# A change to a kernel

A Trainium2 kernel in raw Bass. Each change is traced through the code before it is run; then its result is given, and at the end why.

## The inputs

From the reference program:

~~~python
kernel_name = 'mk_xattn_ffn_d1_seqx_r8_c3f5f6'
~~~

The reference program's inputs, by name, type and shape:

~~~text
x: float32 [4, 512, 128]
ctx_1024: float32 [4, 77, 128]
mask_BxS2_bf0: bool [4, 77]
L0_xattn_Wq: float32 [128, 128]
L0_xattn_bq: float32 [128]
L0_xattn_Wk: float32 [128, 128]
L0_xattn_bk: float32 [128]
L0_xattn_Wv: float32 [128, 128]
L0_xattn_bv: float32 [128]
L0_xattn_Wo: float32 [128, 128]
L0_xattn_bo: float32 [128]
L0_ffn_w_r1: float32 [128, 32]
L0_ffn_b_r1: float32 [32]
L0_ffn_w_r2: float32 [32, 8]
L0_ffn_b_r2: float32 [8]
L0_ffn_w_h1: float32 [128, 32]
L0_ffn_b_h1: float32 [32]
L0_ffn_w_h2: float32 [32, 1]
L0_ffn_b_h2: float32 [1]
L0_ffn_expert_w1: float32 [8, 256, 64]
L0_ffn_expert_b1: float32 [8, 64]
L0_ffn_expert_w2: float32 [8, 64, 384]
L0_ffn_expert_b2: float32 [8, 384]
L0_ffn_w_s1: float32 [256, 64]
L0_ffn_b_s1: float32 [64]
L0_ffn_w_s2: float32 [64, 384]
L0_ffn_b_s2: float32 [384]
L0_ffn_shared_weight: float32 []
L0_ffn_w_f1: float32 [128, 256]
L0_ffn_b_f1: float32 [256]
L0_ffn_w_f2: float32 [256, 128]
L0_ffn_b_f2: float32 [128]
L0_ffn_integration_weight: float32 [128]
L0_ffn_mu: float32 [128]
~~~

## The kernel

This version passes the check below. Parts that the changes do not touch are left out, as marked.

~~~python
from contextlib import ExitStack
import numpy as np
import concourse.bass as bass
from concourse import mybir
F32 = mybir.dt.float32
F32R = mybir.dt.float32r
BF16 = mybir.dt.bfloat16
U32 = mybir.dt.uint32
U8 = mybir.dt.uint8
ACT = mybir.ActivationFunctionType
ALU = mybir.AluOpType
AX_X = mybir.AxisListType.X
P = 128
B, S, D = 4, 512, 128
KL = 77
NH, DH = 16, 8
NG = 4
NS = 4
ROWS = 32
ONE_ROW = 3 * DH
MAX_ROW = ONE_ROW + 1
NT = S // P
E, H = 8, 64
NK = E * H // P
NB = B
ONE_UNIT = H
LAST = 2 * NB - 1
NEG = -float(2 ** 100)
EPS = 1e-5
# ... lines 30 to 37 stand in the diff
def shape_constants():
    c = np.zeros((P, C_END), np.float32)
# ... lines 40 to 51 left out
PLACES = {
    "ln1": ((None, None, -42.12, None), 0), "ln1r": ((None, -34.38, None, None), 0),
# ... lines 54 to 61 stand in the diff
    "vput": ((None, None, None, -8), 0), "lgx": ((None, None, 29.75, 33.39), 0), "bc": ((34.03, 34.63, 35.42, None), 1.21),
}
SETUP = {
# ... lines 65 to 68 left out
    "kput": ((None, -30.295, None, None), 0.01), "kproj": ((-34.86, -30.31, -30.84, None), 0.01),
    "vproj": ((-17.39, None, -16.97, None), 0), "setup2": ((None, 0.78, 1.31, None), 0),
# ... lines 71 to 88 stand in the diff
    ("mix", 2): (None, None, 25.07, None), ("tail", 0): (30.7, 31.76, None, None),
    ("tail", 1): (36.41, 34.46, 40.81, None), ("fin", 0): (46.94, None, 49.93, None),
# ... lines 91 to 103 stand in the diff
    for table, batches in ((PLACES, B), (SETUP, 1)):
        for stage, (at, pitch) in table.items():
            if at[e] is not None:
                placed += [(at[e] + NH * b + pitch * k + PAIRED.get(stage, (0, 0))[k % 2], (stage, b, k))
                           for b in range(batches) for k in range(STAGE_COUNT.get(stage, 1))]
    placed += [(at[e], key) for key, at in FIRST_FFN.items() if at[e] is not None]
# ... lines 110 to 116 stand in the diff
    return order + [key for at, key in placed]
def act_steps(stage, i, k):
    if stage == "tail":
# ... lines 120 to 149 stand in the diff
    width = (part.stop - part.start) // NT
    return [slice(part.start + width * i, part.start + width * (i + 1)) for i in range(NT)]
# ... lines 152 to 155 left out
        self.before, self.steps = {}, steps
        for stage in order:
            self.before[stage] = total
            total += steps(*stage)
    def __call__(self, stage, b, k=0, i=None):
# ... lines 161 to 163 left out
    for stage, b, k in order:
# ... lines 165 to 170 left out
        elif stage in ("cols", "vecs", "ctxT", "kproj", "vproj", "xT", "q", "mT", "S", "o", "x2T", "r1", "lg", "bc"):
# ... lines 172 to 174 left out
        for key in keys:
# ... lines 176 to 180 left out
def xattn_moe_kernel(nc, x, ctx, mask, Wq, bq, Wk, bk, Wv, bv, Wo, bo, w_r1, b_r1, w_r2, b_r2, w_h1, b_h1,
# ... lines 182 to 185 left out
    act_at, dve_at = Done(order["act"], act_steps), Done(order["dve"], dve_steps)
    pool_at = Done(order["pool"], pool_steps, POOL_CLEARS + 1)
    with ExitStack() as stack:
        def sb(name, shape, dt=F32):
            return stack.enter_context(nc.sbuf_tensor(name, shape, dt))
        def sem(name):
            return stack.enter_context(nc.semaphore(name))
        cst = sb("cst", [P, C_END])
        ident = cst[:, C_IDENT:C_IDENT + P]
        ident_bf = sb("ident_bf", [P, P], BF16)
        ones = sb("ones", [P, P])
# ... lines 197 to 203 left out
        xnT = sb("xnT", [P, 2, S])
        taken = sb("taken", [P, 2, S], F32R)
        qs = sb("qs", [P, 2, NG, S], F32R)
        KB = sb("KB", [P, B, NG, NS, KL], F32R)
        VO = sb("VO", [P, 2, NS, NG, 2, ROWS])
        values = sb("values", [KL, B, D])
        ctx_tok = sb("ctx_tok", [P, B, D])
# ... lines 211 to 232 stand in the diff
        hr = sb("hr", [P, S // NT])
        logits = sb("logits", [P, NT, E])
# ... lines 235 to 241 left out
        vec_rows = sb("vec_rows", [V_END, P])
        cols = sb("cols", [P, V_END])
# ... lines 244 to 251 left out
        b2_s = sb("b2_s", [P, 3 * D], BF16)
# ... lines 253 to 256 left out
        wh2_sb = sb("wh2_sb", [P, NT, P])
        xT = sb("xT", [P, NB, S])
        Wb = sb("Wb", [P, 2, NB, S])
        Ib = sb("Ib", [P, 2, NB, S], BF16)
        OH = sb("OH", [P, 2, NB, S], BF16)
        hid = sb("hid", [P, NK + 1, S])
        w2_in = hid[:].rearrange("p j s -> p (j s)")[:, 0:(NK + 1) * 3 * D].rearrange("p (j o) -> p j o", o=3 * D)
        masked = sb("masked", [P, NK, S])
# ... lines 265 to 267 left out
        shared_hi = sb("shared_hi", [P, S], F32R)
        keys_split = Wb[:].rearrange("p u b s -> p (u b s)")[:, 0:2 * B * KL].rearrange("p (i b k) -> p i b k", i=2, b=B)
        mask_hi = qs[:].rearrange("p u g s -> p (u g) s")
        mask_lo = KB[:].rearrange("p b g j k -> p (b g j k)")[:, 0:2 * NK * S].rearrange("p (u s) -> p u s", s=S)
        shared_lo = taken[:, 0, :]
        vT = VO[:].rearrange("p u j g h r -> p (u j g h r)").rearrange("p (b n) -> p b n", b=B)
# ... lines 274 to 284 stand in the diff
        G = bank[0:3]
        ST = bank[3:6]
        PV = bank[6:8]
        CT = [[bank[3], bank[4], bank[5]], [bank[6], bank[7], bank[2]]]
        const_in, vec_in, attw_in, ctx_in, proj_in, ffnw_in = (
            sem(n) for n in ("const_in", "vec_in", "attw_in", "ctx_in", "proj_in", "ffnw_in"))
        x_in = [sem(f"x_in{b}") for b in range(B)]
        out_done = sem("out_done")
        max_in = sem("max_in")
        act_done, dve_done, pool_done = sem("act_done"), sem("dve_done"), sem("pool_done")
# ... lines 295 to 301 stand in the diff
            return [0, 2, 1] if (s, k) == (LAST, 2) else [0, 1, 2][:chunks(s)] if k < 2 else [1, 2, 0] if s >= NB else [1, 0]
        def chunk_no(s, k, q):
            if k == 2 and q < chunks(s):
                q = chunk_order(s, k).index(q)
            return sum(3 * chunks(i) for i in range(s)) + k * chunks(s) + q
# ... lines 307 to 320 left out
        before = {}
        for key, (i, n) in jobs.items():
# ... lines 323 to 326 left out
        def await_product(eng, key):
            i, n = jobs[key]
            eng.wait_ge(bank_full[i], n + 1)
            return G[i]
        @block.sync
        def _(sp):
            def load(dst, src, signal):
                with nc.allow_non_contiguous_dma(reason="small parameters"):
                    sp.dma_start(dst, src).then_inc(signal, 16)
# ... lines 336 to 342 left out
            load(qk_rows[0:NG], bq.rearrange("(j g d) -> g j d", j=NS, g=NG), attw_in)
            load(qk_rows[NG:2 * NG], bk.rearrange("(j g d) -> g j d", j=NS, g=NG), attw_in)
# ... lines 345 to 352 stand in the diff
            sp.wait_ge(pool_done, 4)
            load(vec_rows[V_B1:V_B1 + 4, :], e_b1.rearrange("(k e) h -> k (e h)", e=2), vec_in)
# ... lines 355 to 387 left out
            for b in range(B):
                cut = parts(NB + b)
                for h, part in enumerate(cut):
                    sp.wait_ge(dve_done, dve_at("fin", NB + b, 0, h + 1))
                    tiles = slice(part.start // P, part.stop // P)
                    sp.dma_start(out[b].rearrange("(t p) d -> p t d", p=P)[:, tiles], x_tok[:, b, tiles]).then_inc(out_done, 16)
            sp.wait_ge(out_done, 16 * sum(len(parts(NB + b)) for b in range(B)))
        @block.gpsimd
        def _(pool):
            n = [0]
            def step(ins):
                ins.then_inc(pool_done, 1)
                n[0] += 1
# ... lines 401 to 407 stand in the diff
                pool.wait_ge(const_in, 16)
                step(pool.tensor_copy(ident_bf[:], ident))
            clears()
            for stage, b, k in order["pool"]:
                if stage == "w1split":
                    pool.wait_ge(ffnw_in, 16 * N_FFN)
# ... lines 414 to 465 stand in the diff
                    step(pool.tensor_tensor(x_tok[:, b], x_tok[:, b], bo_row[:].unsqueeze(1).to_broadcast([P, NT, D]), ALU.add))
                elif stage == "lgx":
                    pool.wait_ge(dve_done, dve_at("lgx", b))
                    if b > 0:
                        pool.wait_ge(act_done, act_at("bc", b - 1, 3))
# ... lines 471 to 477 left out
        def _(pe):
            def open_bank(key):
                if key in before:
                    pe.wait_ge(*read_by(before[key]))
                return G[jobs[key][0]]
            def full(key, last):
                last.then_inc(bank_full[jobs[key][0]], 1)
            def ffn_stage(stage, s, k):
                c, second = s % NB, s >= NB
# ... lines 487 to 497 stand in the diff
                        full((stage, s, j), last)
                elif stage == "w2":
                    n = 3 * s + k
# ... lines 501 to 518 stand in the diff
                        if k > 0:
                            pe.matmul(t[:], lhsT=b2_s[:, o:o + D], rhs=OH[:, k - 1, c, :], start=True, stop=False)
# ... lines 521 to 532 stand in the diff
                    for h, part in enumerate(parts(s)):
                        pe.wait_ge(dve_done, dve_at("mix", s, 2) - len(parts(s)) + h + 1)
                        t = open_bank(("h1", s, h))
                        for i, quarter in enumerate(quarters(part)):
                            last = pe.matmul(t[ROWS * i:ROWS * (i + 1), folded(part)], lhsT=wh1_sb[:], rhs=xnext[:, quarter], start=True, stop=True)
# ... lines 538 to 541 left out
                elif stage == "tail":
                    for h, part in enumerate(parts(s)):
                        t = open_bank(("h2", s, h))
                        pe.wait_ge(act_done, act_at("tail", s, 0, 3 * h + 1))
                        for i, quarter in enumerate(quarters(part)):
                            last = pe.matmul(t[:, quarter], lhsT=wh2_sb[:, i], rhs=hh[:, folded(part)], start=True, stop=True)
# ... lines 548 to 560 left out
            for stage, b, k in order["pe"]:
# ... lines 562 to 603 left out
                elif stage == "mT":
                    pe.wait_ge(dve_done, dve_at("S", b, NG * NT - 1))
                    for i in range(NT):
                        last = pe.transpose(t[:, i * P:(i + 1) * P], m_tok[:, b % 2, i, :], ident)
                    full((stage, b, k), last)
                elif stage == "sc":
                    g, j, n = k // NS, k % NS, b * NH + k
                    if k == 0:
                        pe.wait_ge(max_in, 16 * NS * (b + 1))
                    if n >= 3:
                        pe.wait_ge(act_done, act_at("exp", (n - 3) // NH, (n - 3) % NH))
# ... lines 615 to 633 stand in the diff
                    for i in range(NT):
                        last = pe.transpose(t[:, i * P:(i + 1) * P], xn[:, 1, i, :], ident)
                    full((stage, b, k), last)
                elif stage == "r1":
                    if b == 0:
                        pe.wait_ge(ffnw_in, 16 * N_FFN)
                    pe.wait_ge(act_done, act_at("x2T", b))
                    for i in range(NT):
                        last = pe.matmul(t[ROWS * i:ROWS * (i + 1), 0:P], lhsT=w_r1_sb[:], rhs=xT[:, b, i * P:(i + 1) * P], start=True, stop=True)
# ... lines 643 to 646 left out
                elif stage == "bc":
                    pe.wait_ge(pool_done, pool_at("lgx", b, 0, k + 1))
                    if k % 2 == 0:
                        last = pe.matmul(t[:], lhsT=ones[:], rhs=diag_w[:, k // 2], start=True, stop=True)
                    else:
                        last = pe.matmul(t[:], lhsT=ones_bf[:], rhs=diag_i[:, k // 2], start=True, stop=True)
# ... lines 653 to 656 left out
        def _(act):
            n = [0]
            def step(ins):
                ins.then_inc(act_done, 1)
                n[0] += 1
                if n[0] > 1:
                    act.wait_ge(act_done, n[0] - 1)
            def settle():
                act.wait_ge(act_done, n[0])
# ... lines 666 to 670 left out
            def functions(chosen):
# ... lines 672 to 678 stand in the diff
                if stage in needs:
                    functions(needs[stage])
                if stage == "ln1r":
                    act.wait_ge(dve_done, dve_at("ln1", b))
                    rstd(0)
                elif stage == "cols":
                    t = await_product(act, (stage, b, k))
# ... lines 686 to 709 left out
                elif stage == "kput":
                    act.wait_ge(dve_done, dve_at("kproj", 0, k, 1))
                    act.wait_ge(pool_done, KEYS_CLEARED)
# ... lines 713 to 715 left out
                elif stage == "xT":
                    t = await_product(act, (stage, b, k))
                    if b >= 2:
# ... lines 719 to 729 stand in the diff
                        act.wait_ge(scores_full, NH * (b - 1))
                    step(act.activation(mT[:, b % 2, :], t[:], ACT.Copy, scale=-1.0))
# ... lines 732 to 742 stand in the diff
                elif stage == "x2T":
                    t = await_product(act, (stage, b, k))
                    step(act.activation(xT[:, b, :], t[:], ACT.Copy))
                elif stage == "r1":
                    t = await_product(act, (stage, b, k))
                    if b > 0:
                        act.wait_ge(dve_done, dve_at("lg", b - 1, 0, 1))
# ... lines 750 to 753 left out
                elif stage == "bc":
                    t = await_product(act, (stage, b, k))
                    step(act.activation((Wb if k % 2 == 0 else Ib)[:, k // 2, b, :], t[:], ACT.Copy))
                elif stage == "halves":
                    s, c = b, b % NB
                    if s == 0:
                        act.wait_ge(scores_full, B * NH)
                        act.wait_ge(dve_done, dve_at("q", B - 1, NG - 1))
                    else:
# ... lines 763 to 776 stand in the diff
                        t = await_product(act, (stage, s, j))
                        rows = slice(0, P if j < NK else H)
                        step(act.activation(hid[rows, j, :], t[rows, :], ACT.Gelu, bias=cols[rows, V_B1 + j:V_B1 + j + 1]))
                elif stage == "tail" and k == 0:
                    s = b
                    if s > 0:
                        await_product(act, ("f2", s - 1, 0))
                    for h, part in enumerate(parts(s)):
                        t = await_product(act, ("h1", s, h))
# ... lines 786 to 789 left out
                elif stage == "tail":
                    s = b
                    if s > 0:
                        act.wait_ge(dve_done, dve_at("tail", s - 1, 1))
                    for h, part in enumerate(parts(s)):
                        t = await_product(act, ("h2", s, h))
                        step(act.activation(th[:, part], t[:, part], ACT.Tanh, bias=half[:, 0:1], scale=0.5))
                        t = await_product(act, ("f2", s, h))
                        step(act.activation(rf[:, part], t[:, part], ACT.Identity, bias=cols[:, V_BF2:V_BF2 + 1]))
                elif stage == "gt":
# ... lines 800 to 807 stand in the diff
                        act.wait_ge(stream_full, chunk_no(s, k, 1) + 1)
# ... lines 809 to 811 left out
                    act.wait_ge(stream_full, chunk_no(s, k, 1) + 1)
                    step(act.activation(st_g[u], CT[u][1][:], ACT.Tanh, scale=0.5))
                    if s >= NB:
                        act.wait_ge(stream_full, chunk_no(s, k, 2) + 1)
                        step(act.activation(st_a[u], CT[u][2][:], ACT.Tanh, scale=0.5))
                elif stage == "sp":
                    u = (3 * b + k) % 2
# ... lines 819 to 826 stand in the diff
                    step(act.activation(st_b[u], CT[u][0][:], ACT.Softplus))
# ... lines 828 to 830 left out
        def _(dve):
            n = [0]
            def step(ins):
                ins.then_inc(dve_done, 1)
                n[0] += 1
                if n[0] > 1:
                    dve.wait_ge(dve_done, n[0] - 1)
            def settle():
                dve.wait_ge(dve_done, n[0])
# ... lines 840 to 860 left out
            for stage, b, k in order["dve"]:
# ... lines 862 to 930 left out
                elif stage == "S":
                    g, i = k // NT, k % NT
                    if b >= 2 and k == 0:
                        await_product(dve, ("mT", b - 2, 0))
                    elif k == 0:
                        dve.wait_ge(pool_done, POOL_CLEARS)
# ... lines 937 to 952 stand in the diff
                    step(dve.tensor_tensor(x_tok[:, b].rearrange("p t d -> p (t d)"), t[:], x_tok[:, b].rearrange("p t d -> p (t d)"), ALU.add))
                    settle()
                    row_stats(1, x_tok[:, b])
                elif stage == "o2x":
                    dve.wait_ge(act_done, act_at("o2r", b))
                    if b > 0:
                        await_product(dve, ("x2T", b - 1, 0))
# ... lines 960 to 996 left out
                elif stage == "bc" and k % 2:
                    dve.wait_ge(act_done, act_at("bc", b, k))
                    step(dve.tensor_scalar(OH[:, k // 2, b, :], Ib[:, k // 2, b, :], cst[:, C_ONEHOT:C_ONEHOT + 1], None, ALU.is_equal))
# ... lines 1000 to 1026 stand in the diff
                    gate, beta, alpha = st_g[u], st_b[u], st_a[u]
                    w = None if k == 0 else Wb[:, k - 1, c, :]
                    sw = half[:, 2:3]
                    if k == 0:
                        dve.wait_ge(act_done, act_at("sp", s, k))
# ... lines 1032 to 1042 left out
                    elif not second:
                        dve.wait_ge(act_done, act_at("sp", s, k))
                        step(dve.tensor_tensor(beta, beta, w, ALU.mult))
# ... lines 1046 to 1053 stand in the diff
                            step(dve.scalar_tensor_tensor(acc_g, acc_g, DT / 2, nerr, ALU.mult, ALU.mult))
                            settle()
                            step(dve.tensor_tensor(xnext, acc_g, xT[:, c, :], ALU.add))
                    elif (s, k) == (LAST, 2):
                        v, known = vT[:, c, :], acc_a
                        dve.wait_ge(act_done, act_at("sp", s, k))
# ... lines 1060 to 1062 left out
                        settle()
                        step(dve.tensor_tensor(alpha, alpha, beta, ALU.add))
# ... lines 1065 to 1071 stand in the diff
                        for h, part in enumerate(parts(s)):
                            dve.wait_ge(act_done, act_at("gt", s, k, h + 2))
# ... lines 1074 to 1077 left out
                    else:
                        dve.wait_ge(act_done, act_at("sp", s, k))
                        dve.wait_ge(act_done, act_at("gt", s, k))
                        step(dve.scalar_tensor_tensor(gate, gate, 1.0, w, ALU.add, ALU.mult))
# ... lines 1082 to 1089 stand in the diff
                            step(dve.scalar_tensor_tensor(acc_g, acc_g, DT / 2, nerr, ALU.mult, ALU.mult))
                            step(dve.tensor_tensor(acc_a, acc_a, xT[:, c, :], ALU.add))
# ... lines 1092 to 1133 left out
~~~

## The check

Each version is built for the chip and then run in the instruction-level simulator with its race detector on. The run must end, and the outputs must be finite and agree with the reference within bounds. A version can fail by a data race, a semaphore race, a deadlock, NaN or inf, wrong values, a read of memory that it has not written, or a refusal by the build. The simulator fills memory that was never written with NaN and refuses most reads of bytes that still belong to an earlier tile.

## Change 1, to the kernel above

~~~diff
--- before.py
+++ after.py
@@ -30,8 +30,9 @@
 DT = 0.1
 EXP_LN, GELU_TANH, SOFTPLUS = 6, 10, 24
 G_BANKS = 3
-MASK_ROUNDED = (3, 5, 7, 8)
-POOL_CLEARS = 9
+PT_TILES = 2 * NS
+MASK_ORDER = (("m", 0), ("m", 1), ("h", 0), ("m", 2), ("h", 1), ("l", 0), ("m", 3), ("h", 2), ("l", 1), ("h", 3), ("l", 2), ("l", 3))
+POOL_CLEARS = 8
 KEYS_CLEARED = 5
 C_IDENT, C_EXPERT, C_ONEHOT, C_LO_Q, C_LO_K, C_SPLIT1, C_SPLIT2, C_RANK, C_END = 0, 128, 132, 133, 134, 135, 136, 137, 145
 V_B1, V_BS1, V_BF1, V_BF2, V_MU, V_IW, V_BH1, V_BR1, V_END = 0, 4, 5, 7, 8, 9, 10, 11, 16
@@ -54,8 +55,8 @@
     "ln1x": ((None, None, -35.42, None), 0), "xbo": ((None, None, None, -36.23), 0),
     "xT": ((-31.17, -30.28, None, None), 0), "q": ((-29.46, -28.18, -28.27, None), 3.43),
     "S": ((-18.44, None, -18.04, None), 0.75), "mT": ((-5.54, -4.58, None, None), 0),
-    "sc": ((-1.83, None, None, None), 1), "exp": ((None, 0, None, None), 1), "pv": ((1.57, None, None, None), 1),
-    "ev": ((None, 15.7, 16.99, None), 0), "norm": ((None, None, 17.18, None), 0),
+    "sc": ((-1.83, None, None, None), 1), "exp": ((None, 0, None, None), 1), "pv": ((4.6, None, None, None), 4),
+    "ev": ((None, 17.2, None, None), 0), "norm": ((None, None, 17.5, None), 0),
     "o": ((19.11, None, 20.07, None), 0), "o2r": ((None, 20.0, None, None), 0), "o2x": ((None, None, 22.19, None), 0),
     "x2T": ((24.03, 25.17, None, None), 0), "r1": ((25.21, 26.09, None, None), 0),
     "lg": ((27.34, None, 27.87, None), 0), "lge": ((None, 29.66, None, None), 0),
@@ -71,18 +72,15 @@
     "w2split": ((None, None, None, -3.1), 0), "w1split": ((None, None, None, 8.32), 0),
 }
 FIRST_FFN = {
-    ("halves", 0, 0): (None, 60.85, None, 61.72), ("round", 0, 0): (None, None, 74.12, None),
-    ("low", 0, 0): (None, None, None, 71.88), ("low", 0, 2): (None, None, None, 75.4),
+    ("halves", 0, 0): (None, 60.85, 61.72, None), ("round", 0, 0): (None, None, 74.12, None),
     ("w1", 0, 0): (64.57, 65.2, None, None), ("mask", 0, 0): (None, None, 70.48, None),
     ("mask", 0, 1): (None, None, 80.85, None), ("w2", 0, 0): (76.04, None, None, None),
 }
 STEP = 24
 FFN_PLACES = {
-    ("halves", 0): (None, -23.08, None, -22.08), ("w1", 0): (-17.13, -16.13, None, None),
+    ("halves", 0): (None, -23.08, -22.08, None), ("w1", 0): (-17.13, -16.13, None, None),
     ("mask", 0): (None, None, -12.64, None), ("mask", 1): (None, None, 6.07, None),
-    ("round", 0): (None, None, -9.58, None), ("low", 0): (None, None, None, -6.88),
-    ("low", 2): (None, None, None, -6.88), ("low", 1): (None, None, None, 2.82),
-    ("add", 1): (None, None, None, 19.32), ("w2", 0): (1.2, None, None, None), ("w2", 1): (2.24, None, None, None),
+    ("round", 0): (None, None, -9.58, None), ("w2", 0): (1.2, None, None, None), ("w2", 1): (2.24, None, None, None),
     ("w2", 2): (17.18, None, None, None), ("sp", 0): (None, 2.8, None, None), ("sp", 1): (None, 9.03, None, None),
     ("sp", 2): (None, 20.25, None, None), ("gt", 0): (None, 7.4, None, None), ("gt", 1): (None, 7.67, None, None),
     ("gt", 2): (None, 13.65, None, None), ("mix", 0): (None, None, 7.98, None), ("mix", 1): (None, None, 15.38, None),
@@ -91,13 +89,13 @@
 }
 TAIL = (("h1", "f1a", "f1b"), ("h2", "f2"))
 LAST_FFN = {
-    ("known", 7, 0): (None, None, None, 192.22), ("sp", 7, 2): (None, 183.61, None, None),
+    ("sp", 7, 2): (None, 183.61, None, None),
     ("gt", 7, 2): (None, 195.38, None, None), ("mix", 7, 2): (None, None, 194.55, None),
     ("fin", 6, 0): (198.24, None, 194.99, None),
 }
 ENGINES = ("pe", "act", "dve", "pool")
-PAIRED = {"sc": (0, -0.9), "pv": (0.4, -0.5)}
-STAGE_COUNT = {"q": NG, "S": NG * NT, "sc": NH, "exp": NH, "pv": NH, "bc": 4, "kproj": NG, "kput": NG}
+PAIRED = {"sc": (0, -0.9)}
+STAGE_COUNT = {"q": NG, "S": NG * NT, "sc": NH, "exp": NH, "pv": NG, "bc": 4, "kproj": NG, "kput": NG}
 def engine_order(engine):
     e = ENGINES.index(engine)
     placed = []
@@ -110,7 +108,6 @@
     placed.sort(key=lambda item: item[0])
     order = [key for at, key in placed]
     placed = [(STEP * s + at[e], (stage, s, k)) for (stage, k), at in FFN_PLACES.items() if at[e] is not None for s in range(2 * NB)]
-    placed += [(at[e], ("known", LAST, 0)) for key, at in LAST_FFN.items() if key[0] == "known" and at[e] is not None]
     placed = [(LAST_FFN[key][e] if key in LAST_FFN else at, key) for at, key in placed]
     placed = [(at, key) for at, key in placed if key not in order and (key[0] != "fin" or key[1] >= NB)]
     placed.sort(key=lambda item: item[0])
@@ -120,30 +117,23 @@
         return len(TAIL[k]) * len(parts(i))
     if stage in ("gt", "halves"):
         return 1 if i < NB else 3 if (stage, i, k) == ("gt", LAST, 2) else 2
-    return {"ln1r": 2, "cols": 3, "vecs": 2, "ctxT": 1, "kput": 2, "kproj": 1, "setup2": 1, "xT": 1, "q": 1, "mT": 1, "exp": 1, "ev": NS, "o2r": 2,
+    return {"ln1r": 2, "cols": 3, "vecs": 2, "ctxT": 1, "kput": 2, "kproj": 1, "setup2": 1, "xT": 1, "q": 1, "mT": 1, "exp": 1, "ev": 2, "o2r": 2,
             "x2T": 1, "r1": 1, "lge": 1, "bc": 1, "w1": NK + 1, "sp": 1}.get(stage, 0)
 def dve_steps(stage, i, k):
     if stage == "mix":
-        return (3, 2, 7)[k] if i < NB else (4, 3, 9 if i < LAST else 10)[k]
+        return (3, 4, 7)[k] if i < NB else (4, 5, 9 if i < LAST else 12)[k]
     if stage == "fin":
         return len(parts(i))
     if stage == "tail":
         return 2 * len(parts(i))
     if stage == "bc":
         return k % 2
-    return {"ln1": 9, "ln1x": 8, "clear": 10, "prep": 10, "kproj": 3, "vproj": 1, "setup2": 13, "q": 1, "S": 1, "ev": NS, "norm": 2,
-            "o": 10, "o2x": 8, "lg": 12, "lgx": 4, "round": 1, "mask": 2 * NK}.get(stage, 0)
-def pool_steps(stage, i, k):
     if stage == "halves":
         return 1 if i < NB else 2
-    return {"xbo": 1, "w1split": 2, "lgx": 4, "w2split": 2, "low": NK if k < 2 else 1, "add": 2, "known": 2, "ones": 2 * NG, "vput": 2 * NG}.get(stage, 0)
-def place_of(j):
-    return 2 * (j % 2) + j // 2
-def num_rows(j):
-    return slice(ROWS * place_of(j), ROWS * (place_of(j) + 1))
-def den_rows(j):
-    other = place_of(j) ^ 1
-    return slice(ROWS * other, ROWS * (other + 1))
+    return {"ln1": 9, "ln1x": 8, "clear": 10, "prep": 10, "kproj": 3, "vproj": 1, "setup2": 13, "q": 1, "S": 1, "norm": 3,
+            "o": 10, "o2x": 8, "lg": 12, "lgx": 4, "round": 2, "mask": 3 * NK}.get(stage, 0)
+def pool_steps(stage, i, k):
+    return {"xbo": 1, "w1split": 2, "lgx": 4, "w2split": 2, "ones": NG, "vput": NG}.get(stage, 0)
 def parts(s):
     return [slice(0, S)] if s < 2 * NB - 1 else [slice(0, S // 2), slice(S // 2, S)]
 def quarters(part):
@@ -211,22 +201,22 @@
         ctxT = sb("ctxT", [P, B * KL])
         bv_row = sb("bv_row", [KL, D])
         mask_words = sb("mask_words", [1, B * KL // 4], U32)
-        mask_row = sb("mask_row", [1, B * KL])
-        sel_mask = sb("sel_mask", [1, NS, ROWS])
         qk_rows = sb("qk_rows", [2 * NG, NS, DH])
-        qk_arr = sb("qk_arr", [2 * NG, NS, ROWS])
         qk_cols = sb("qk_cols", [P, 2, NG])
         qk_taken = sb("qk_taken", [P, 2, NG])
         W_att = sb("W_att", [P, 4, D])
         Wq_sb, Wk_sb, Wv_sb, Wo_sb = (W_att[:, i, :] for i in range(4))
         WqA = sb("WqA", [P, NG, NS, ROWS])
         WkA = sb("WkA", [P, NG, NS, ROWS])
-        x_halves = sb("x_halves", [P, 2, S], F32R)
+        x_hi = sb("x_hi", [P, S], F32R)
         m_tok = sb("m_tok", [P, 2, NT, P])
         mT = sb("mT", [P, 2, S], F32R)
-        PT = sb("PT", [P, 4, S])
+        PT = sb("PT", [P, PT_TILES, S])
+        spare = PT[:, PT_TILES - 1, :]
+        mask_row, sel_mask = spare[0:1, 0:B * KL], spare[0:1, 3 * P:4 * P].rearrange("p (j r) -> p j r", j=NS)
+        qk_arr = PT[0:2 * NG, PT_TILES - 2, 0:P].rearrange("p (j r) -> p j r", j=NS)
         rden = sb("rden", [P, S])
-        oT = sb("oT", [P, 2, S])
+        oT = sb("oT", [P, S])
         w_r1_sb = sb("w_r1_sb", [P, D // 4])
         w_r2_sb = sb("w_r2_sb", [P, NT, E])
         br2_row = sb("br2_row", [P, E])
@@ -274,11 +264,11 @@
         flat = [t[:].rearrange("p u t d -> p u (t d)") for t in (xn, m_tok)]
         st_b, st_g = [flat[0][:, 0, :], xnT[:, 1, :]], [flat[1][:, u, :] for u in range(2)]
         st_a = [t[:].rearrange("p g j r -> p (g j r)") for t in (WqA, WkA)]
-        acc_g, acc_a = oT[:, 0, :], xnT[:, 0, :]
+        acc_g, acc_a = oT[:], xnT[:, 0, :]
         nerr, tmp = ctx_tok[:].rearrange("p b d -> p (b d)"), W_att[:].rearrange("p w d -> p (w d)")
-        x_hi, x_lo = (x_halves[:, i, :] for i in range(2))
+        x_lo = mT[:, 1, :]
         v_hi, v_lo = taken[:, 1, :], mT[:, 0, :]
-        xnext, hh = oT[:, 1, :], flat[0][:, 1, :]
+        xnext, hh = PT[:, 2, :], flat[0][:, 1, :]
         fh = diag_w[:].rearrange("p u t d -> p u (t d)")
         th, rf, zf = rden, PT[:, 0, :], PT[:, 1, :]
         bank = [stack.enter_context(nc.psum_tensor(f"bank{i}", [P, 512], F32)) for i in range(8)]
@@ -295,7 +285,7 @@
         bank_full = [sem(f"bank_full{i}") for i in range(G_BANKS)]
         scores_full, pv_done, stream_full = sem("scores_full"), sem("pv_done"), sem("stream_full")
         block = stack.enter_context(nc.Block())
-        N_VEC, N_ATT, N_CTX, N_PROJ, N_FFN = 9, 5, 1, 8, 25
+        N_VEC, N_ATT, N_CTX, N_PROJ, N_FFN = 9, 5, 1, 5, 25
         def chunks(s):
             return 2 if s < NB else 3
         def chunk_order(s, k):
@@ -345,8 +335,7 @@
             load(mask_words[:], row(mask), attw_in)
             load(Wv_sb, Wv, proj_in)
             load(bv_row[:], bv.partition_broadcast(KL), proj_in)
-            for j in range(NS):
-                load(W_att[ROWS * place_of(j):ROWS * (place_of(j) + 1), 3, :], Wo[ROWS * j:ROWS * (j + 1)], proj_in)
+            load(Wo_sb, Wo, proj_in)
             load(bo_row[:], bo.partition_broadcast(P), proj_in)
             load(br2_row[:], b_r2.partition_broadcast(P), proj_in)
             load(x_tok[:, 1], x[1].rearrange("(t p) d -> p t d", p=P), x_in[1])
@@ -401,7 +390,7 @@
                 if n[0] > 1:
                     pool.wait_ge(pool_done, n[0] - 1)
             def clears():
-                tiles = [vec_rows[:], w2_in[:, NK], w_r2_sb[:], wh2_sb[:], KB[:].bitcast(F32), VO[:], m_tok[:], PT[:], b2_s[:]]
+                tiles = [vec_rows[:], w2_in[:, NK], w_r2_sb[:], wh2_sb[:], KB[:].bitcast(F32), VO[:], m_tok[:], b2_s[:]]
                 assert len(tiles) == POOL_CLEARS
                 for t in tiles:
                     step(pool.memset(t, 0.0))
@@ -414,52 +403,22 @@
                     step(pool.tensor_copy(w1_hi[:], w1_in))
                     pool.wait_ge(pool_done, n[0])
                     step(pool.tensor_tensor(w1_lo[:], w1_in, w1_hi[:].bitcast(F32), ALU.subtract))
-                elif stage == "halves":
-                    pool.wait_ge(act_done, act_at("halves", b))
-                    step(pool.tensor_tensor(x_lo, xT[:, b % NB, :], x_hi.bitcast(F32), ALU.subtract))
-                    if b >= NB:
-                        step(pool.tensor_tensor(v_lo, vT[:, b % NB, :], v_hi.bitcast(F32), ALU.subtract))
                 elif stage == "w2split":
                     pool.wait_ge(ffnw_in, 16 * N_FFN)
                     step(pool.tensor_copy(w2_hi[:], w2_in))
                     pool.wait_ge(pool_done, n[0])
                     step(pool.tensor_tensor(w2_lo[:], w2_in, w2_hi[:].bitcast(F32), ALU.subtract))
-                elif stage == "low" and k < 2:
-                    if b == 0:
-                        pool.wait_ge(scores_full, B * NH)
-                    else:
-                        pool.wait_ge(stream_full, chunk_no(b - 1, k + 1, chunks(b - 1)))
-                    for j in range(NK):
-                        pool.wait_ge(dve_done, dve_at("mask", b, k, MASK_ROUNDED[j]))
-                        step(pool.tensor_tensor(mask_lo[:, k * NK + j, :], masked[:, j, :], mask_hi[:, k * NK + j, :].bitcast(F32), ALU.subtract))
-                elif stage == "low":
-                    pool.wait_ge(dve_done, dve_at("round", b))
-                    if b > 0:
-                        pool.wait_ge(stream_full, chunk_no(b - 1, 1, 0))
-                    step(pool.tensor_tensor(shared_lo, hid[:, NK, :], shared_hi[:].bitcast(F32), ALU.subtract))
-                elif stage == "known":
-                    pool.wait_ge(pool_done, n[0])
-                    step(pool.tensor_tensor(acc_g, acc_g, nerr, ALU.mult))
-                    step(pool.tensor_tensor(acc_a, acc_a, vT[:, b % NB, :], ALU.mult))
-                elif stage == "add":
-                    u = (3 * b + k) % 2
-                    pool.wait_ge(dve_done, dve_at("mix", b, k))
-                    step(pool.tensor_tensor(acc_a, acc_a, st_b[u] if b < NB else st_a[u], ALU.add))
-                    step(pool.tensor_tensor(acc_g, acc_g, st_g[u] if b < NB else st_b[u], ALU.add))
                 elif stage == "ones":
                     pool.wait_ge(pool_done, POOL_CLEARS)
                     for g in range(NG):
-                        for half_of in range(2):
-                            step(pool.memset(VO[:, :, 2 * half_of:2 * half_of + 2, g, 1 - half_of, DH * g:DH * (g + 1)], 1.0))
+                        step(pool.memset(VO[:, :, :, g, 1, DH * g:DH * (g + 1)], 1.0))
                 elif stage == "vput":
                     pool.wait_ge(dve_done, dve_at("vproj", 0))
                     if b >= 2:
-                        pool.wait_ge(pv_done, NH * (b - 1))
+                        pool.wait_ge(pv_done, NG * (b - 1))
                     for g in range(NG):
-                        for half_of in range(2):
-                            heads = slice(2 * half_of, 2 * half_of + 2)
-                            step(pool.tensor_copy(VO[0:KL, b % 2, heads, g, half_of, DH * g:DH * (g + 1)],
-                                                  values[:, b].rearrange("p (j g d) -> p j g d", j=NS, g=NG)[:, heads, g, :]))
+                        step(pool.tensor_copy(VO[0:KL, b % 2, :, g, 0, DH * g:DH * (g + 1)],
+                                              values[:, b].rearrange("p (j g d) -> p j g d", j=NS, g=NG)[:, :, g, :]))
                 elif stage == "xbo":
                     pool.wait_ge(proj_in, 16 * N_PROJ)
                     pool.wait_ge(dve_done, dve_at("ln1x", b))
@@ -487,11 +446,11 @@
                 if stage == "w1":
                     if s == 0:
                         pe.wait_ge(pool_done, pool_at("w1split", 0))
-                    pe.wait_ge(pool_done, pool_at("halves", s))
+                    pe.wait_ge(dve_done, dve_at("halves", s))
                     for j in range(NK + 1):
                         t = open_bank((stage, s, j))
                         for f in range(2 if second else 1):
-                            hi, lo = (x_hi, x_lo) if f == 0 else (v_hi, v_lo)
+                            hi, lo = (x_hi[:], x_lo) if f == 0 else (v_hi, v_lo)
                             pe.matmul(t[:], lhsT=w1_hi[:, f, j], rhs=hi, start=(f == 0), stop=False)
                             pe.matmul(t[:], lhsT=w1_lo[:, f, j], rhs=hi, start=False, stop=False)
                             last = pe.matmul(t[:], lhsT=w1_hi[:, f, j], rhs=lo, start=False, stop=(f == second))
@@ -501,18 +460,17 @@
                     if n == 0:
                         pe.wait_ge(act_done, act_at("exp", B - 1, NH - 1))
                     if n == 1:
-                        pe.wait_ge(act_done, act_at("ev", B - 1))
-                        pe.wait_ge(dve_done, dve_at("ev", B - 1))
+                        pe.wait_ge(dve_done, dve_at("norm", B - 1))
                     if n == 3 * NB + 1:
                         pe.wait_ge(*read_by(last_g2))
                     if n >= 2:
                         so, ko = (n - 2) // 3, (n - 2) % 3
                         pe.wait_ge(act_done, act_at("sp", so, ko))
                         pe.wait_ge(act_done, act_at("gt", so, ko))
+                    if n == 0:
+                        pe.wait_ge(pool_done, pool_at("w2split", 0))
                     if k == 0:
-                        pe.wait_ge(pool_done, pool_at("low", s, 2))
-                    else:
-                        pe.wait_ge(dve_done, dve_at("mask", s, k - 1))
+                        pe.wait_ge(dve_done, dve_at("round", s))
                     for q in chunk_order(s, k):
                         t = CT[n % 2][q]
                         o = D * (1, 2, 0)[q]
@@ -521,12 +479,15 @@
                             units = [(j, mask_hi[:, (k - 1) * NK + j, :], mask_lo[:, (k - 1) * NK + j, :]) for j in range(NK)]
                         else:
                             units = [(NK, shared_hi[:], shared_lo)]
+                        first = k > 0 and q == chunk_order(s, k)[0]
                         for j, hi, lo in units:
+                            if first:
+                                pe.wait_ge(dve_done, dve_at("mask", s, k - 1, MASK_ORDER.index(("h", j)) + 1))
                             pe.matmul(t[:], lhsT=w2_hi[:, j, o:o + D], rhs=hi, start=(k == 0), stop=False)
                             pe.matmul(t[:], lhsT=w2_lo[:, j, o:o + D], rhs=hi, start=False, stop=False)
-                        if k > 0 and q == chunk_order(s, k)[0]:
-                            pe.wait_ge(pool_done, pool_at("low", s, k - 1))
                         for j, hi, lo in units:
+                            if first:
+                                pe.wait_ge(dve_done, dve_at("mask", s, k - 1, MASK_ORDER.index(("l", j)) + 1))
                             last = pe.matmul(t[:], lhsT=w2_hi[:, j, o:o + D], rhs=lo, start=False, stop=(j == units[-1][0]))
                         last.then_inc(stream_full, 1)
                 elif stage == "tail" and k == 0:
@@ -615,19 +576,21 @@
                     pe.matmul(ST[n % 3][0:KL, :], lhsT=KB[:, b, g, j, :], rhs=qs[:, b % 2, g, :],
                               start=True, stop=True).then_inc(scores_full, 1)
                 elif stage == "pv":
-                    g, j, n = k // NS, k % NS, b * NH + k
                     if k == 0:
                         pe.wait_ge(pool_done, pool_at("vput", b))
                     if b > 0 and k == 0:
-                        pe.wait_ge(act_done, act_at("ev", b - 1))
-                        pe.wait_ge(dve_done, dve_at("ev", b - 1))
-                    pe.wait_ge(act_done, act_at("exp", b, k))
-                    pe.matmul(PV[j // 2][2 * ROWS * (j % 2):2 * ROWS * (j % 2 + 1), :], lhsT=VO[:, b % 2, j, g].rearrange("p h r -> p (h r)"), rhs=PT[:, n % 4, :],
-                              start=(g == 0), stop=(g == NG - 1)).then_inc(pv_done, 1)
+                        pe.wait_ge(dve_done, dve_at("norm", b - 1))
+                    for of, into in enumerate(PV):
+                        for j in range(NS):
+                            if of == 0:
+                                pe.wait_ge(act_done, act_at("exp", b, NS * k + j))
+                            last = pe.matmul(into[ROWS * j:ROWS * (j + 1), :], lhsT=VO[0:KL, b % 2, j, k, of],
+                                             rhs=PT[0:KL, (b * NH + NS * k + j) % PT_TILES, :], start=(k == 0), stop=(k == NG - 1))
+                    last.then_inc(pv_done, 1)
                 elif stage == "o":
                     pe.wait_ge(dve_done, dve_at("norm", b))
                     for i in range(NT):
-                        last = pe.matmul(t[:, i * P:(i + 1) * P], lhsT=oT[:, b % 2, i * P:(i + 1) * P], rhs=Wo_sb, start=True, stop=True)
+                        last = pe.matmul(t[:, i * P:(i + 1) * P], lhsT=oT[:, i * P:(i + 1) * P], rhs=Wo_sb, start=True, stop=True)
                     full((stage, b, k), last)
                 elif stage == "x2T":
                     pe.wait_ge(dve_done, dve_at("o2x", b))
@@ -672,7 +635,7 @@
                 if loaded[0] != chosen:
                     act.add_instruction(mybir.InstLoadActFuncSet(name=nc.get_next_instruction_name(), act_func_set_id=chosen, ins=[], outs=[]))
                     loaded[0] = chosen
-            needs = {"ln1r": EXP_LN, "vecs": EXP_LN, "exp": EXP_LN, "o2r": EXP_LN, "r1": GELU_TANH, "lge": EXP_LN,
+            needs = {"ln1r": EXP_LN, "vecs": EXP_LN, "exp": EXP_LN, "ev": EXP_LN, "o2r": EXP_LN, "r1": GELU_TANH, "lge": EXP_LN,
                      "w1": GELU_TANH, "tail": GELU_TANH, "gt": GELU_TANH, "sp": SOFTPLUS}
             functions(EXP_LN)
             for stage, b, k in order["act"]:
@@ -719,11 +682,12 @@
                         await_product(act, ("q", b - 2, NG - 1))
                     step(act.activation(xnT[:, b % 2, :], t[:], ACT.Copy))
                 elif stage == "ev":
-                    act.wait_ge(pv_done, NH * (b + 1))
-                    if b >= 2:
-                        await_product(act, ("o", b - 2, 0))
-                    for j in range(NS):
-                        step(act.activation(oT[num_rows(j), b % 2, :], PV[j // 2][num_rows(j), :], ACT.Copy))
+                    act.wait_ge(pv_done, NG * (b + 1))
+                    if b > 0:
+                        act.wait_ge(dve_done, dve_at("norm", b - 1))
+                    step(act.activation(rden[:], PV[1][:], ACT.Ln))
+                    settle()
+                    step(act.activation(rden[:], rden[:], ACT.Exp, scale=-1.0))
                 elif stage == "mT":
                     t = await_product(act, (stage, b, k))
                     if b >= 2:
@@ -732,11 +696,9 @@
                 elif stage == "exp":
                     i = b * NH + k
                     act.wait_ge(scores_full, i + 1)
-                    if i == 0:
-                        act.wait_ge(pool_done, POOL_CLEARS)
-                    if i >= 4:
-                        act.wait_ge(pv_done, i - 3)
-                    step(act.activation(PT[0:KL, i % 4, :], ST[i % 3][0:KL, :], ACT.Exp, scale=float(DH) ** -0.5))
+                    if i >= PT_TILES:
+                        act.wait_ge(pv_done, (i - PT_TILES) // NS + 1)
+                    step(act.activation(PT[0:KL, i % PT_TILES, :], ST[i % 3][0:KL, :], ACT.Exp, scale=float(DH) ** -0.5))
                 elif stage == "o2r":
                     act.wait_ge(dve_done, dve_at("o", b))
                     rstd(1)
@@ -763,14 +725,14 @@
                         await_product(act, ("w1", s - 1, NK))
                     if s >= NB:
                         act.wait_ge(dve_done, dve_at("tail", c, 1))
-                    step(act.activation(x_hi, xT[:, c, :], ACT.Copy))
+                    step(act.activation(x_hi[:], xT[:, c, :], ACT.Copy))
                     if s >= NB:
                         step(act.activation(v_hi, vT[:, c, :], ACT.Copy))
                 elif stage == "w1":
                     s = b
                     if s > 0:
                         act.wait_ge(dve_done, dve_at("mask", s - 1, 1))
-                        act.wait_ge(pool_done, pool_at("low", s - 1, 2))
+                        act.wait_ge(dve_done, dve_at("round", s - 1))
                     else:
                         act.wait_ge(pool_done, pool_at("w2split", 0))
                     for j in range(NK + 1):
@@ -800,8 +762,6 @@
                     s, u = b, (3 * b + k) % 2
                     if 3 * s + k >= 2:
                         act.wait_ge(dve_done, dve_at("mix", (3 * s + k - 2) // 3, (3 * s + k - 2) % 3))
-                    if k == 0 and s > 0:
-                        act.wait_ge(pool_done, pool_at("add", s - 1, 1))
                     if (s, k) == (LAST, 2):
                         act.wait_ge(stream_full, chunk_no(s, k, 2) + 1)
                         step(act.activation(st_a[u], CT[u][2][:], ACT.Tanh, scale=0.5))
@@ -819,8 +779,6 @@
                     i = 3 * b + k - 2
                     if i >= 0:
                         act.wait_ge(dve_done, dve_at("mix", i // 3, i % 3))
-                    if k == 0 and b > 0:
-                        act.wait_ge(pool_done, pool_at("add", b - 1, 1))
                     if i == -2:
                         act.wait_ge(bank_full[jobs[("xT", B - 1, 0)][0]], jobs[("xT", B - 1, 0)][1] + 1)
                     act.wait_ge(stream_full, chunk_no(b, k, 0) + 1)
@@ -937,16 +895,15 @@
                     t = await_product(dve, (stage, b, k))
                     heads = m_tok[:, b % 2, i, 0:NH].rearrange("p (j g) -> p g j", g=NG)[:, g, :]
                     step(dve.tensor_reduce(heads, t[:, 0:NS * KL].rearrange("p (j k) -> p j k", j=NS), AX_X, ALU.max))
-                elif stage == "ev":
-                    dve.wait_ge(pv_done, NH * (b + 1))
-                    for j in reversed(range(NS)):
-                        step(dve.tensor_copy(rden[num_rows(j), :], PV[j // 2][den_rows(j), :]))
                 elif stage == "norm":
-                    settle()
-                    step(dve.reciprocal(rden[:], rden[:]))
-                    settle()
                     dve.wait_ge(act_done, act_at("ev", b))
-                    step(dve.tensor_tensor(oT[:, b % 2, :], oT[:, b % 2, :], rden[:], ALU.mult))
+                    if b > 0:
+                        await_product(dve, ("o", b - 1, 0))
+                    step(dve.tensor_tensor(oT[:], PV[1][:], rden[:], ALU.mult))
+                    settle()
+                    step(dve.scalar_tensor_tensor(rden[:], oT[:], 2.0, rden[:], ALU.subtract, ALU.mult))
+                    settle()
+                    step(dve.scalar_tensor_tensor(oT[:], PV[0][:], -1.0, rden[:], ALU.mult, ALU.mult))
                 elif stage == "o":
                     t = await_product(dve, (stage, b, k))
                     dve.wait_ge(pool_done, pool_at("xbo", b))
@@ -1000,27 +957,32 @@
                 elif stage == "round":
                     if b > 0:
                         dve.wait_ge(stream_full, chunk_no(b - 1, 1, 0))
-                        dve.wait_ge(pool_done, pool_at("low", b - 1, 2))
                     dve.wait_ge(act_done, act_at("w1", b))
                     step(dve.tensor_copy(shared_hi[:], hid[:, NK, :]))
+                    settle()
+                    step(dve.tensor_tensor(shared_lo, hid[:, NK, :], shared_hi[:].bitcast(F32), ALU.subtract))
+                elif stage == "halves":
+                    dve.wait_ge(act_done, act_at("halves", b))
+                    step(dve.tensor_tensor(x_lo, xT[:, b % NB, :], x_hi[:].bitcast(F32), ALU.subtract))
+                    if b >= NB:
+                        step(dve.tensor_tensor(v_lo, vT[:, b % NB, :], v_hi.bitcast(F32), ALU.subtract))
                 elif stage == "mask":
                     s, c = b, b % NB
                     if s > 0:
                         dve.wait_ge(stream_full, chunk_no(s - 1, k + 1, chunks(s - 1)))
                     else:
                         dve.wait_ge(scores_full, B * NH)
-                    if (s, k) > (0, 0):
-                        dve.wait_ge(pool_done, pool_at("low", s if k else s - 1, 1 - k))
-                    def rounded(j):
-                        step(dve.tensor_copy(mask_hi[:, k * NK + j, :], masked[:, j, :]))
-                    for j in range(NK):
-                        if k == 0:
-                            dve.wait_ge(act_done, act_at("w1", s, 0, j + 1))
-                        step(dve.scalar_tensor_tensor(masked[:, j, :], Ib[:, k, c, :], cst[:, C_EXPERT + j:C_EXPERT + j + 1],
-                                                      hid[:, j, :], ALU.is_equal, ALU.mult))
-                        if j > 0:
-                            rounded(j - 1)
-                    rounded(NK - 1)
+                    for what, j in MASK_ORDER:
+                        u = k * NK + j
+                        if what == "m":
+                            if k == 0:
+                                dve.wait_ge(act_done, act_at("w1", s, 0, j + 1))
+                            step(dve.scalar_tensor_tensor(masked[:, j, :], Ib[:, k, c, :], cst[:, C_EXPERT + j:C_EXPERT + j + 1],
+                                                          hid[:, j, :], ALU.is_equal, ALU.mult))
+                        elif what == "h":
+                            step(dve.tensor_copy(mask_hi[:, u, :], masked[:, j, :]))
+                        else:
+                            step(dve.tensor_tensor(mask_lo[:, u, :], masked[:, j, :], mask_hi[:, u, :].bitcast(F32), ALU.subtract))
                 elif stage == "mix":
                     s, c, i = b, b % NB, 3 * b + k
                     u, second = i % 2, b >= NB
@@ -1046,8 +1008,10 @@
                         settle()
                         dve.wait_ge(act_done, act_at("gt", s, k))
                         step(dve.scalar_tensor_tensor(gate, gate, 1.0, beta, ALU.add, ALU.mult))
+                        if k == 1:
+                            step(dve.tensor_tensor(acc_a, acc_a, beta, ALU.add))
+                            step(dve.tensor_tensor(acc_g, acc_g, gate, ALU.add))
                         if k == 2:
-                            dve.wait_ge(pool_done, pool_at("add", s, 1))
                             step(dve.tensor_tensor(acc_a, acc_a, beta, ALU.add))
                             step(dve.tensor_tensor(acc_g, acc_g, gate, ALU.add))
                             step(dve.tensor_tensor(vT[:, c, :], acc_a, nerr, ALU.mult))
@@ -1065,7 +1029,9 @@
                         settle()
                         step(dve.scalar_tensor_tensor(alpha, alpha, DT / 4, w, ALU.mult, ALU.mult))
                         settle()
-                        dve.wait_ge(pool_done, pool_at("known", s))
+                        step(dve.tensor_tensor(acc_g, acc_g, nerr, ALU.mult))
+                        step(dve.tensor_tensor(acc_a, acc_a, vT[:, c, :], ALU.mult))
+                        settle()
                         step(dve.scalar_tensor_tensor(known, acc_a, 0.5, acc_g, ALU.mult, ALU.add))
                         settle()
                         step(dve.scalar_tensor_tensor(known, known, DT / 2, xT[:, c, :], ALU.mult, ALU.add))
@@ -1082,8 +1048,10 @@
                         settle()
                         step(dve.scalar_tensor_tensor(alpha, alpha, 1.0, gate, ALU.add, ALU.mult))
                         step(dve.tensor_tensor(beta, gate, beta, ALU.mult))
+                        if k == 1:
+                            step(dve.tensor_tensor(acc_a, acc_a, alpha, ALU.add))
+                            step(dve.tensor_tensor(acc_g, acc_g, beta, ALU.add))
                         if k == 2:
-                            dve.wait_ge(pool_done, pool_at("add", s, 1))
                             step(dve.tensor_tensor(acc_a, acc_a, alpha, ALU.add))
                             step(dve.tensor_tensor(acc_g, acc_g, beta, ALU.add))
                             step(dve.scalar_tensor_tensor(acc_a, acc_a, DT / 4, vT[:, c, :], ALU.mult, ALU.mult))
~~~

### Trace

1. Hunks in order.
- Constants: PT_TILES=8, MASK_ORDER (12 entries), POOL_CLEARS 9→8.
- Places: pv now 4 stages at 4.6 with pitch 4; ev only on ACT at 17.2; norm 17.5.
- FIRST_FFN, FFN_PLACES, LAST_FFN: halves moves to DVE; low, add and known vanish from Pool.
- Step counts: ev 2, norm 3, round 2, mask 12, mix k=1 +2, last mix +2.
- Buffers: PT has 8 tiles; mask_row, sel_mask and qk_arr alias tiles 7 and 6; oT single; x_lo=mT[:,1]; xnext=PT[:,2].
- Loads: one Wo load, N_PROJ 8→5.
- Pool: PT clear dropped; ones and vput use one half each.
- PE: w1 and w2 waits; pv as 32-row matmuls into both PV banks; o reads the single oT.
- ACT: ev is Ln then Exp; exp runs over 8 tiles; waits on add and low removed.
- DVE: norm, round, halves, mask and mix.

2. Counts. The clears are vec_rows, w2_in, w_r2, wh2, KB, VO, m_tok, b2_s: eight. KB is fifth, matching KEYS_CLEARED=5, and `sp.wait_ge(pool_done, 4)` still covers the first four. proj_in gets Wv, bv, Wo, bo, br2: five.

3. Is the attention output still in Wo's row order? Row 32j+8g+d of PV[0] comes from `VO[0:KL, b%2, j, k, of]`, with heads split as (j g d); that is Wo's natural order. Ones fill 8g..8g+7 of half 1, so all 128 rows of PV[1] hold a denominator. Per the Trainium skill's PSUM page, first_mm clears a bank × 32-partition quadrant; each j has its own quadrant, so start at k==0 harms no neighbour.

4. norm arithmetic. rden≈1/den; oT=den·rden; rden=(oT-2)·rden; oT=(PV0·-1)·rden. This is a Newton step with the right sign. Each stage has one PSUM input, and `settle()` separates dependent steps. Three steps are counted as 3. oT reuse is closed by `await_product(dve, ("o", b - 1, 0))`.

5. PT slots. exp i=8 writes tile 0 and waits pv_done≥1, i.e. pv 0, which read tiles 0..3. i=12 waits 2. i=16 waits 3, and pv 2 read tile 0. i=63 waits (55)//4+1=14, for tile 7, last read by pv(3,1), the 14th. `pv` never reads rows above KL, since its rhs is `PT[0:KL, ...]`. The setup aliases in tiles 6 and 7 are first overwritten by exp 6 and 7, which wait for scores that PE issues after setup; some setup readers are in lines left out.

6. mask on DVE. `step` issues n, then waits for n-1, so a dependence at distance 2 is safe. m0 idx 0→h0 idx 2; h3 idx 9→l3 idx 11; the others are further apart. PE waits index+1: h0 at 3, l3 at 12. Is the b2_s matmul, now ahead of the mask wait, too early for OH? PE already waited on round(s), which follows bc on DVE. That closes it.

7. mix. First form at k=1: beta, gate, acc_a, acc_g make 4 steps; gate to acc_g is distance 2. Second form: 3+2=5, alpha to acc_a at distance 2. Last: 10+2=12. Staging buffers are guarded by the mix i-2 wait, which now covers the adds.

8. halves. x_lo=mT[:,1] is written after ACT halves, which waits `scores_full, B * NH`; for s>0 it also waits for the w1(s-1) products. Ordered.

9. Engine order needs a check, because pv and ev moved while w1(0) stayed. `engine_order` sorts by `item[0]`, with PLACES appended before FIRST_FFN. On PE, sc(b,k) is at 16b-1.83+k (odd k 0.9 earlier).
- First trips: sc 0..7 precede pv 0 at 4.6. sc 11 at 8.27 waits exp 8, which waits pv 0. This runs.
- Middle, at the batch edge: sc 19 (16.27) waits exp 16 (16), which waits pv_done 3, i.e. pv 2 at 12.6. pv 3 is at 16.6. ACT ev(0) at 17.2 comes after exp 16 and 17. This runs.
- Last trip, b=3: pv(3,3) is at 4.6+48+12=64.6. FIRST_FFN has `("w1", 0, 0): (64.57, 65.2, None, None)`, so PE runs all of w1(0) before pv(3,3). In the old code the last pv was at 1.57+48+15-0.5=64.07, ahead of w1.

10. Does that reversal matter on ACT? ev(3) is at 17.2+48=65.2 and w1(0) is at 65.2. In doubles 17.2 is 17.19999999999999929; adding 48 gives 65.19999999999999929. Doubles near 65 are 1.42e-14 apart, and the nearest is the double for 65.2. So the keys are equal. The sort is stable, and ev came from PLACES, so ACT runs ev(3) first, then w1(0). The old ev was at 63.7.

11. Following the waits: ACT ev(3) executes `act.wait_ge(pv_done, NG * (b + 1))`, i.e. 16. The sixteenth increment is pv(3,3) on PE. PE is in w1(0), which loops `for j in range(NK + 1)`, five products, each with `open_bank((stage, s, j))`. `G = bank[0:3]` has three banks. Could five products be opened without ACT? By count, at the latest the fourth needs a bank that an earlier w1 product occupies, and `pe.wait_ge(*read_by(before[key]))` waits for its reader. That reader is the ACT w1 Gelu step, queued behind ev(3). The body of `read_by` is left out, but the only printed reader of w1 products is ACT w1.

12. Can anything break the ring? ACT's queue is in program order, and a wait blocks what follows; PE issues pv(3,3) only after w1's waits. No other stage increments pv_done. So PE holds at w1(0) j=3, ACT holds at ev(3) with pv_done at 15, and DVE then holds at norm(3), which needs ev.

13. SBUF: PT +8192; oT and x_halves −4096; mask_row, sel_mask and qk_arr −2256: net +1840 bytes. Too many tiles are left out to form a total.

14. Weighing: arithmetic, step counts and buffer reuse close. The cycle PE w1(0) → ACT w1(0) behind ev(3) → pv(3,3) behind PE w1(0) is fixed by static order, so it occurs on every schedule. The forecast is a deadlock at the end of batch 3's attention, the one soft point being the exact tie at 65.2.

Verdict before the run: it deadlocks (chance of passing: 6 in 100).

### Result

The version deadlocked.

~~~text
DeadlockException: Deadlock detected!
simulate(): machine quiescent with 40 timeline(s) still parked — deadlock:
  core 0 I-124: parked on SemWait { wait: SyncWait { sync_type: semaphore, id: 113, ant_name: Some("dve_done"), wait_mode: sem_ge_imm, wait_value: Some(635), wait_reg: None }, receive_overhead_ns: 0 }
  core 0 I-259: parked on SemWait { wait: SyncWait { sync_type: semaphore, id: 113, ant_name: Some("dve_done"), wait_mode: sem_ge_imm, wait_value: Some(363), wait_reg: None }, receive_overhead_ns: 8 }
  core 0 I-2762: parked on SemWait { wait: SyncWait { sync_type: semaphore, id: 119, ant_name: Some("pv_done"), wait_mode: sem_ge_imm, wait_value: Some(16), wait_reg: None }, receive_overhead_ns: 4 }
  core 0 I-4281: parked on SemWait { wait: SyncWait { sync_type: semaphore, id: 112, ant_name: Some("act_done"), wait_mode: sem_ge_imm, wait_value: Some(147), wait_reg: None }, receive_overhead_ns: 11 }
  core 0 I-968: parked on SemWait { wait: SyncWait { sync_type: semaphore, id: 112, ant_name: Some("act_done"), wait_mode: sem_ge_imm, wait_value: Some(148), wait_reg: None }, receive_overhead_ns: 29 }
[cut]
~~~

## Trying a fix

Steps 9 to 12 found this: `pv_done` ≥ 16 is ACT's `ev` of batch 3; `act_done` 147 is its last step, awaited by `norm`; 148 is the first Gelu of `w1(0)`, awaited by PE before `pv(3,3)`. A repair must place PE's `w1(0)` after 64.6.

~~~diff
--- before.py
+++ after.py
@@ -74,5 +74,5 @@
 FIRST_FFN = {
     ("halves", 0, 0): (None, 60.85, 61.72, None), ("round", 0, 0): (None, None, 74.12, None),
-    ("w1", 0, 0): (64.57, 65.2, None, None), ("mask", 0, 0): (None, None, 70.48, None),
+    ("w1", 0, 0): (64.65, 65.2, None, None), ("mask", 0, 0): (None, None, 70.48, None),
     ("mask", 0, 1): (None, None, 80.85, None), ("w2", 0, 0): (76.04, None, None, None),
 }
~~~

At 64.65 PE issues `pv(3,3)` at 64.6 first. Its sixteenth increment frees `ev`, then `norm` and the Gelu steps, whichever way the ACT tie at 65.2 falls. No step count or buffer changes, and no other printed PE stage lies between the two places. The remaining risk is what the deadlock hid, such as the rewritten `mix` and `mask` stages. That risk looks modest. Chance of passing: 82 in 100.

The patched version passed the check.

The pass confirms that putting PE's `w1(0)` behind `pv(3,3)` ends the deadlock; the patched version was not run on a chip. It cures the fault and gives up only the earlier place of `w1(0)` on PE. "A repair must place PE's `w1(0)` after 64.6" is too strong: an earlier place for `pv` also restores the order. That 147 and 148 belong to `norm` and PE was inferred, since the message names no engine.

## Why change 1 failed

The rule comes from the code: a wait holds back everything after it in the same engine's order, so a wait may not depend on work queued behind it on any path through the engines. Before the change the place 64.07 of the last `pv` kept that order; no semaphore did. The same ring would hang a chip (not run).

The trace in hindsight. Steps 9 to 12 decided it, and they hold in the recount. One clause of step 4 is false without effect: `norm`'s middle step reads only `oT` and `rden`, so each step has at most one PSUM input, not one each. Step 11 rested on the left-out body of `read_by` and the left-out job table; the waits on 147 and 148 fit its reading. The soft point of step 14, the tie, went as step 10 computed: the wait for 16 shows ACT held at `ev`. The failing run does not show whether the values of steps 3 and 4 are right, but the patched version keeps the lines of steps 3, 4 and 8 and passes in the simulator. Step 5 left some setup readers of the PT aliases unseen.

To carry over. When a change moves stages in a table of places that fixes each engine's order, recompute the places of the last batch against neighbouring phases on every engine, ties included, and follow any newly reversed pair for a cycle through banks and semaphores.
